# A change to a kernel

A Trainium2 kernel in raw Bass. Each change is traced through the code before it is run; then its result is given, and at the end why.

## The inputs

From the reference program:

~~~python
kernel_name = 'mk_audio_tower_d1_tok_audfeat512_r4_428c8b'
~~~

The reference program's inputs, by name, type and shape:

~~~text
x: float32 [16, 512, 128]
L0_tok_W0: float32 [128, 1024]
L0_tok_b0: float32 [128]
L0_tok_pos0: float32 [1, 127, 128]
L0_tok_W1: float32 [128, 2048]
L0_tok_b1: float32 [128]
L0_tok_pos1: float32 [1, 63, 128]
L0_tok_W2: float32 [128, 4096]
L0_tok_b2: float32 [128]
L0_tok_pos2: float32 [1, 31, 128]
L0_tok_scale_emb: float32 [3, 128]
L0_attn_w_qkv: float32 [384, 128]
L0_attn_w_agg: float32 [128, 128]
L0_attn_b_agg: float32 [128]
L0_ffn_expert_weights: float32 [1024, 2]
L0_ffn_expert_indices: int32 [1024, 2]
L0_ffn_w1: float32 [8, 128, 512]
L0_ffn_w2: float32 [8, 512, 128]
~~~

## The kernel

This version passes the check below. Parts that the changes do not touch are left out, as marked.

~~~python
from contextlib import ExitStack
import concourse.bass as bass
from concourse import mybir
F32 = mybir.dt.float32
F32R = mybir.dt.float32r
I32 = mybir.dt.int32
U32 = mybir.dt.uint32
ALU = mybir.AluOpType
ACT = mybir.ActivationFunctionType
AX_X = mybir.AxisListType.X
P = 128
BATCH, CTX = 16, 512
# ... lines 13 to 15 left out
N = sum(N_SCALE)
N0 = 104
N1 = N - N0
TILE_N = (N0, N1)
NE = N + 1
NB = -(-N // 32)
TAPS = sum(PATCHES)
# ... lines 23 to 28 left out
PHASES = 4
T_FFN, TOP_K, EXPERTS, FFN = 1024, 2, 8, 512
FC = FFN // P
N_TILES = T_FFN * TOP_K // P + EXPERTS - 1
FFN_B = -(-T_FFN // N)
FJ = 2 * FFN_B
COLS = FJ * TOP_K
def ffn_rows(b, t):
    return max(0, min(TILE_N[t], T_FFN - N * b - N0 * t))
FFN_TILES = [(b, t) for b in range(FFN_B) for t in range(2) if ffn_rows(b, t)]
def table(b, t):
    return FFN_B * t + b
ROW = 132
ID, WEIGHT = P, P + 1
NO_TOKEN = 4096.0
E0 = 7
ROUND_TILES = (3, 3, 3, 3, 3, 3, 3, 2)
ROUNDS = len(ROUND_TILES)
ROUND = max(ROUND_TILES)
TILES_BEFORE = [sum(ROUND_TILES[:n]) for n in range(ROUNDS + 1)]
assert TILES_BEFORE[-1] == N_TILES
WT_PARTS = ((0, 2), (2, 4), (4, 6), (6, 8), (8, 16), (16, 24), (24, 32), (32, 40), (40, 48), (48, 56))
X_SUBS = (2, 2)
X_PARTS = (tuple((0, 0, ph, ph + 1) for ph in range(PHASES))
           + tuple((g, sub, ph, ph + 2) for g, sub in ((0, 1), (1, 0), (1, 1)) for ph in (0, 2)))
def unit(scale, g, b0, nb):
    return scale, g, ((0, N_SCALE[scale], b0, nb),)
# ... lines 56 to 64 left out
LAST_ZEROS = (3, 3)
FIRSTS = (0, 1, 2, 0)
SECOND = (1, 2, 0, 1)
C_IDENT, C_TRI, C_ONES, C_IOTA = 0, P, 2 * P, 3 * P
C_THR = C_IOTA + COLS * EXPERTS
C_LT = C_THR + P
C_TILE = C_LT + 64
C_IDS = C_TILE + N_TILES * EXPERTS
C_SEL = C_IDS + COLS
C_FREE = C_SEL + 2 * P
C_END = C_FREE + 1
def piece_cols(piece):
    return piece[1] * piece[3]
def tap_at(scale, c):
    return c % PHASES * 2 + c // PHASES if scale == 0 else TAP_AT[scale] + c
def steps_of(u):
    scale, g, pieces = UNITS[u]
    if u == 0:
        return [(u, k, i, c) for ph in range(PHASES) for k in range(3) for c in (ph, ph + PHASES)
                for i in range(len(pieces))]
# ... lines 85 to 87 left out
def unit_ends():
    ends, at = {}, 0
    for c in sorted(PLAN):
        for half in range(2):
            much = sum(PLAN[c][3:] if half else PLAN[c][:3])
            for s in LEFT[at:at + much]:
                if s == steps_of(s[0])[-1]:
                    assert s is LEFT[at + much - 1], (c, half, s)
                    ends[(c, half)] = s[0]
            at += much
    assert at == len(LEFT), (at, len(LEFT))
# ... lines 99 to 103 left out
def x_parts_for(g, piece, taps):
    first, n, b0, nb = piece
    size = GROUP // X_SUBS[g]
    subs = range(b0 // size, (b0 + nb - 1) // size + 1)
# ... lines 108 to 110 left out
def build(nc, x0, x1, wt, pos, bias, wqkv, wagg, bagg, consts, ew, ei, w1, w2, z0, out):
    with ExitStack() as ctx:
        def sb(name, shape, dt=F32):
            return ctx.enter_context(nc.sbuf_tensor(name, shape, dt))
        def sem(name):
            return ctx.enter_context(nc.semaphore(name))
# ... lines 117 to 122 left out
        c_sb = sb("c_sb", [P, C_END])
# ... lines 124 to 141 left out
        probs = sb("probs", [P, 2, HALF, 2, NE])
        o_raw = sb("o_raw", [P, 2, NB, 32])
        warm = {ACT.Exp: sb("warm_exp", [P, 1]), ACT.Gelu: sb("warm_gelu", [P, 1])}
        o_tok = sb("o_tok", [P, 2, NB, 32])
        rden = sb("rden", [P, 2, NB])
        o_sb = sb("o_sb", [P, NB, 2, DH])
# ... lines 148 to 157 stand in the diff
        lt_t = sb("lt_t", [P, EXPERTS, EXPERTS])
        base_e = sb("base_e", [P, EXPERTS])
        end_e = sb("end_e", [P, EXPERTS])
        base_s = sb("base_s", [P, EXPERTS])
        slot_f = sb("slot_f", [P, COLS])
        slot_u = sb("slot_u", [P, COLS], U32)
        te_f = sb("te_f", [P, N_TILES])
        te_i = sb("te_i", [P, N_TILES], I32)
        zero = sb("zero", [P, P])
        zs0 = sb("zs0", [P, ROUND, ROW])
        slot_w = sb("slot_w", [P, N_TILES])
# ... lines 169 to 172 left out
        z2 = sb("z2", [P, 2, 2, TOP_K, ROW])
        with nc.sbuf_tensor("counts", [P, 2, COLS, EXPERTS], F32) as counts, \
                nc.sbuf_tensor("onehot", [P, COLS, EXPERTS], F32) as onehot, \
                nc.sbuf_tensor("ahead0", [P, 16 + COLS, EXPERTS], F32) as ahead0, \
                nc.sbuf_tensor("ahead1", [P, 16 + COLS, EXPERTS], F32) as ahead1, \
                nc.sbuf_tensor("rank", [P, COLS, EXPERTS], F32) as rank, \
                nc.sbuf_tensor("cmp_t", [P, EXPERTS, 16], F32) as cmp_t, \
                nc.sbuf_tensor("te_t", [P, N_TILES, EXPERTS], F32) as te_t:
            pass
        ahead = (ahead0, ahead1)
        h1k = sb("h1k", [P, FFN_B, 2, P])
# ... lines 184 to 199 left out
        x_raw, x_hi, x_lo = (x_raw0, x_raw1), (x_hi0, x_hi1), (x_lo0, x_lo1)
        w1_sb = sb("w1_sb", [P, EXPERTS, FFN])
        w2_sb = sb("w2_sb", [P, EXPERTS, FC, P])
        w1_now = sb("w1_now", [P, ROUND, FFN])
        w2_now = sb("w2_now", [P, ROUND, FC, P])
        hidT = sb("hidT", [P, ROUND, FC, P])
# ... lines 206 to 211 stand in the diff
        m_ps = ctx.enter_context(nc.psum_tensor("m_ps", [P, 3, 512], F32))
        e_ps = ctx.enter_context(nc.psum_tensor("e_ps", [P, 512], F32))
        last_probs = w1_sb[:].rearrange("p e f -> p (e f)")[:, 0:2 * HALF * 2 * NE].rearrange(
            "p (b t u n) -> p b t u n", b=2, t=HALF, u=2)
        def q_hi(b):
            return pair_a[:, b % 2, :, 0]
# ... lines 218 to 221 left out
        def k_b(b):
            return pair_b[:, b % 2, :, 0]
        def qk_ps():
            return m_ps[:, 0, 0:2 * N].rearrange("p (w n) -> p w n", w=2)
        def agg_bank(b):
            return e_ps[:, 2 * P:4 * P] if b == BATCH - 2 else m_ps[:, 0, 2 * P:4 * P]
# ... lines 228 to 234 stand in the diff
        idx_in, ew_in = sem("idx_in"), sem("ew_in")
        x_in = [sem(f"x_in{m}") for m in range(len(X_PARTS))]
        wt_in = [sem(f"wt_in{s}") for s in range(len(WT_PARTS))]
        w1_in, w2_in = sem("w1_in"), sem("w2_in")
        zero_set, z_cleared = sem("zero_set"), sem("z_cleared")
        pads_set, psum_set = sem("pads_set"), sem("psum_set")
        consts_r = sem("consts_r")
# ... lines 242 to 258 left out
        agg_done, h1_ready = sem("agg_done"), sem("h1_ready")
        stored = [sem(f"stored{i}") for i in range(2)]
# ... lines 261 to 264 left out
        eps2_added, rstd2_ready, z2_ready = sem("eps2_added"), sem("rstd2_ready"), sem("z2_ready")
        z2_twice, idx_ready, slot_w_ready = sem("z2_twice"), sem("idx_ready"), sem("slot_w_ready")
        scattered = [sem(f"scattered{i}") for i in range(2)]
        zs_turned, zsT_ready = sem("zs_turned"), sem("zsT_ready")
        zs_in = [sem(f"zs_in{i}") for i in range(2)]
        w1_ready, w2_ready, hid_done, hidT_ready = sem("w1_ready"), sem("w2_ready"), sem("hid_done"), sem("hidT_ready")
# ... lines 271 to 277 stand in the diff
            def load_wt(n):
                lo, hi = WT_PARTS[n]
                sp.dma_start(w_raw[:, lo:hi], wt[:, lo:hi]).then_inc(wt_in[n], 16)
            def load_x(m):
                g, sub, p0, p1 = X_PARTS[m]
                sp.dma_start(x_raw[g][:, sub, p0:p1], x_of[g][:, sub, p0:p1]).then_inc(x_in[m], 16)
# ... lines 284 to 291 left out
            sp.dma_start(comb[:], pos).then_inc(small_in, 16)
            sp.dma_start(bias_sb[:], bias).then_inc(small_in, 16)
            sp.dma_start(ei_sb[:], ei).then_inc(idx_in, 16)
            sp.dma_start(c_sb[:], consts).then_inc(consts_in, 16)
            sp.dma_start(wqkv_sb[:].rearrange("p w n -> p (w n)"), wqkv.rearrange("p w n -> p (w n)")).then_inc(wqkv_in, 16)
            sp.dma_start(bagg_sb[:], bagg).then_inc(agg_in, 16)
            sp.dma_start(wagg_sb[:], wagg).then_inc(agg_in, 16)
# ... lines 299 to 302 left out
            sp.dma_start(ew_sb[:], ew).then_inc(ew_in, 16)
            sp.dma_start(z_dram, z0).then_inc(z_cleared, 16)
            def load_experts(lo, hi):
                sp.wait_ge(tok_done, units_for(GROUP - 1))
                sp.dma_start(w1_sb[:, lo:hi], w1[lo:hi].rearrange("e h f -> h e f")).then_inc(w1_in, 16)
                sp.dma_start(w2_sb[:, lo:hi], w2[lo:hi].rearrange("e (c p) d -> p e c d", p=P)).then_inc(w2_in, 16)
            def place(b, pair, odd, u, parts):
                half = HALF * DH
                to, of = pair[odd:P:2, b % 2, u], qk[half * u:half * (u + 1), parts]
                sp.dma_start(to.bitcast(F32), of.bitcast(F32)).then_inc(qk_placed[b % 2], 16)
            def place_qk(b):
                sp.wait_ge(qk_hi_ready, b + 1)
                if b < 2:
                    sp.wait_ge(units_set, 2)
                else:
                    sp.wait_ge(s2_done, 2 * b - 2)
                for u in range(2):
                    place(b, pair_a, 0, u, slice(0, 2))
                sp.wait_ge(qk_lo_ready, b + 1)
                for u in range(2):
                    place(b, pair_a, 1, u, slice(0, 4, 3))
# ... lines 324 to 333 stand in the diff
                if b == BATCH - 1:
                    return
                sp.dma_start(out[b][N0:N, :], h1[0:N1, b % 2, 1, :]).then_inc(stored[b % 2], 16)
            def load_zs(n):
                if n == 1:
                    sp.wait_ge(tok_done, len(UNITS))
                elif n >= 2:
                    sp.wait_ge(zs_turned, n - 1)
                    sp.wait_ge(idx_ready, n - 1)
                    sp.wait_ge(slot_w_ready, n - 1)
                sp.dma_start(zs[n % 2][:, 0:ROUND_TILES[n], :],
                             z_dram[TILES_BEFORE[n] * P:TILES_BEFORE[n + 1] * P, :].rearrange("(i p) d -> p i d", p=P)
                             ).then_inc(zs_in[n % 2], 16)
            for c in range(-1, BATCH + 1):
# ... lines 348 to 350 left out
                if 1 <= c <= EXPERTS // 2:
                    load_experts(2 * c - 2, 2 * c)
                if n == -1:
                    for i in range(2):
                        sp.wait_ge(scattered[i], 16 * TOP_K * len([b for b, t in FFN_TILES if b % 2 == i]))
                    load_zs(0)
# ... lines 357 to 371 stand in the diff
            g = nc.gpsimd
            g.memset(zero[:], 0.0).then_inc(zero_set, 1)
            g.memset(eps_t[:], EPS)
            g.memset(mhalf_t[:], -0.5)
            g.memset(qk[:, :, N:NE].bitcast(F32), 0.0)
            g.memset(q_max[:, :, N:NE].bitcast(F32), 0.0)
# ... lines 378 to 384 left out
            def stage1(b):
# ... lines 386 to 388 left out
                g.tensor_tensor(var_eps[:], mv[:, :, 1], eps_t[:], ALU.add).then_inc(eps_added, 1)
                pool.wait_ge(eps_added, b + 1)
                g.tensor_tensor(rstd[:], var_eps[:], mhalf_t[:], ALU.pow).then_inc(rstd_ready, 1)
            def keep_h(b):
                pool.wait_ge(z_ready, b * 2 + 2)
                if b > 3:
                    pool.wait_ge(h1_ready, b - 3)
                g.tensor_tensor(hb[:, b % 4], h_sb[:], bagg_sb[:].unsqueeze(1).to_broadcast([P, 2, P]),
                                ALU.add).then_inc(hb_ready, 1)
            def ffn_rstd(b):
                pool.wait_ge(mv2_ready, 2 * b + 2)
                g.tensor_tensor(var_eps2[:], mv2[:, :, 1], eps_t[:], ALU.add).then_inc(eps2_added, 1)
                pool.wait_ge(eps2_added, b + 1)
                g.tensor_tensor(rstd2[:], var_eps2[:], mhalf_t[:], ALU.pow).then_inc(rstd2_ready, 1)
            def two_rows(b):
                pool.wait_ge(z2_ready, 2 * b + 2)
# ... lines 405 to 414 stand in the diff
                pool.wait_ge(z2_twice, 3 * b + 3)
            def scatter(b, t, k):
                n, col = ffn_rows(b, t), table(b, t) * TOP_K + k
                g.indirect_dma_start(
                    z_dram, bass.IndirectOffsetOnAxis(ap=slot_u[0:n, col:col + 1], axis=0),
                    z2[0:n, b % 2, t, k, :], None).then_inc(scattered[b % 2], 16)
            def lo_x(m):
# ... lines 422 to 424 left out
                g.tensor_tensor(x_lo[g_][:, sub, p0:p1], x_raw[g_][:, sub, p0:p1],
                                x_hi[g_][:, sub, p0:p1].bitcast(F32), ALU.subtract).then_inc(x_lo_ready, 1)
# ... lines 427 to 430 left out
            def scatter_y(n, i):
                if not (0 <= n < ROUNDS and i < ROUND_TILES[n]):
                    return
                if n == ROUNDS - 1:
                    pool.wait_ge(y_last, i + 1)
                else:
# ... lines 437 to 452 stand in the diff
                for i in range(lo, min(hi, ROUND_TILES[n])):
                    e = pool.value_load(te_i[0:1, TILES_BEFORE[n] + i:TILES_BEFORE[n] + i + 1],
                                        min_val=0, max_val=EXPERTS - 1)
                    if n:
                        pool.wait_ge(hid_done, TILES_BEFORE[n - 1] + i + 1)
                    g.tensor_copy(w1_now[:, i, :],
                                  w1_sb[:, bass.ds(e, 1), :].rearrange("p a f -> p (a f)")).then_inc(w1_ready, 1)
            def fetch_w2(n):
                if not 0 <= n < ROUNDS:
                    return
                for i in range(ROUND_TILES[n]):
                    e = pool.value_load(te_i[0:1, TILES_BEFORE[n] + i:TILES_BEFORE[n] + i + 1],
# ... lines 465 to 467 left out
                    g.tensor_copy(w2_now[:, i].rearrange("p c d -> p (c d)"),
                                  w2_sb[:, bass.ds(e, 1), :, :].rearrange("p a c d -> p (a c d)")).then_inc(w2_ready, 1)
            for c in range(-2, BATCH):
# ... lines 471 to 476 left out
                if 0 <= b - 1 < FFN_B - 1:
# ... lines 478 to 482 left out
                if 0 <= b < FFN_B:
# ... lines 484 to 490 left out
                    if b == FFN_B - 1:
# ... lines 492 to 502 left out
                if b == FFN_B - 1:
# ... lines 504 to 512 left out
                    second_scores(c, 1)
                scatter_y(n - 1, 2)
                if n >= 0 and c + 2 < BATCH:
                    keep_h(c + 2)
                if 0 <= b < FFN_B - 1:
                    second_scores(c, 1)
# ... lines 519 to 524 stand in the diff
            def h_copy(b):
                act.wait_ge(h_turned, b + 1)
                if b:
                    act.wait_ge(hb_ready, b)
                    act.wait_ge(z_ready, 2 * b)
                s.copy(h_sb[:], m_ps[:, 1, 0:2 * P].rearrange("p (t d) -> p t d", t=2)).then_inc(h_ready, 1)
# ... lines 531 to 546 left out
            def exps(b, blk):
                n = TILE_N[blk]
# ... lines 549 to 562 left out
            def weigh_y(n):
# ... lines 564 to 566 left out
                if n >= 2:
                    act.wait_ge(y_out[n % 2], 16 * sum(ROUND_TILES[n % 2:n:2]))
                act.wait_ge(slot_w_ready, n + 1)
                for i in range(ROUND_TILES[n]):
                    at = TILES_BEFORE[n] + i
                    s.activation(y_sb[:, n % 2, i, :], e_ps[:, i * P:(i + 1) * P], ACT.Copy,
                                 scale=slot_w[:, at:at + 1]).then_inc(y_ready, 1)
            def last_y(i):
                n, at = ROUNDS - 1, TILES_BEFORE[ROUNDS - 1] + i
                act.wait_ge(y_done, ROUNDS)
                if i == 0:
                    act.wait_ge(y_out[n % 2], 16 * sum(ROUND_TILES[n % 2:n:2]))
                    act.wait_ge(slot_w_ready, n + 1)
                s.activation(y_sb[:, n % 2, i, :], e_ps[:, i * P:(i + 1) * P], ACT.Copy,
                             scale=slot_w[:, at:at + 1]).then_inc(y_last, 1)
            def last_exps(b):
                act.wait_ge(w1_ready, N_TILES)
                for i, (banks, f, blk) in enumerate(zip(SECOND, (0, 0, 1, 1), (0, 1, 0, 1))):
                    n = TILE_N[blk]
# ... lines 586 to 590 left out
            def gelu(n, i):
                if not (0 <= n < ROUNDS and i < ROUND_TILES[n]):
                    return
                act.wait_ge(hid_done, TILES_BEFORE[n] + i + 1)
                s.activation(hidT[:, i].rearrange("p c s -> p (c s)"), e_ps[:] if i % 2 else m_ps[:, 1, :],
                             ACT.Gelu).then_inc(hidT_ready, 1)
            def first_zsT_copy():
                act.wait_ge(zs_turned, 1)
                m = ROUND_TILES[0]
                s.copy(zsT[:, 0:m, :].rearrange("p i s -> p (i s)"), e_ps[:, 0:m * P]).then_inc(zsT_ready, 1)
            def load_table(func):
                s.activation(warm[func][:], c_sb[:, C_ONES:C_ONES + 1], func)
# ... lines 603 to 610 left out
            def counts_copy():
                act.wait_ge(counted, 2)
                s.copy(counts[:].rearrange("p a c e -> p (a c e)"),
                       s_ps[:, 3, 0:2 * COLS * EXPERTS]).then_inc(counts_ready, 1)
# ... lines 615 to 630 left out
            for c in range(-2, BATCH):
# ... lines 632 to 658 left out
                elif 0 <= c + 1 < BATCH:
# ... lines 660 to 678 left out
            act.wait_ge(h1_ready, BATCH + 1)
            s.dma_start(out[BATCH - 1][N0:N, :], h1[0:N1, (BATCH - 1) % 2, 1, :]).then_inc(stored[(BATCH - 1) % 2], 16)
        @block.vector
        def _(dve):
            v = nc.vector
            v.memset(m_ps[:], 0.0).then_inc(psum_set, 1)
            def hT_evac(u):
# ... lines 686 to 688 left out
                at = 0
                for i, (first, n, b0, nb) in enumerate(pieces):
# ... lines 691 to 693 left out
                    ps = bank[:, at:at + n * nb].rearrange("p (s n b) -> p s b n", s=subs, n=n)
                    at += n * nb
                    ins = v.tensor_tensor(
                        hT[:, g, b0:b0 + nb, a:a + n].rearrange("p (s b) n -> p s b n", s=subs), ps,
                        comb[:, a:a + n].unsqueeze(1).unsqueeze(1).to_broadcast([P, subs, nb // subs, n]),
                        ALU.add)
                ins.then_inc(hT_ready, 1)
            def lo_w(n):
                lo, hi = WT_PARTS[n]
                dve.wait_ge(w_hi_ready, n + 1)
                v.tensor_tensor(w_lo[:, lo:hi], w_raw[:, lo:hi], w_hi[:, lo:hi].bitcast(F32),
                                ALU.subtract).then_inc(w_lo_ready, 1)
            def lo_x(m):
                g, sub, p0, p1 = X_PARTS[m]
                dve.wait_ge(x_hi_ready, m + 1)
                v.tensor_tensor(x_lo[g][:, sub, p0:p1], x_raw[g][:, sub, p0:p1],
                                x_hi[g][:, sub, p0:p1].bitcast(F32), ALU.subtract).then_inc(x_lo_ready, 1)
            steps = [0]
            def link(ins):
                steps[0] += 1
                ins.then_inc(route, 1)
                dve.wait_ge(route, steps[0])
            def prepare_consts():
                dve.wait_ge(consts_in, 16)
                v.tensor_copy(ident_r[:], ident).then_inc(consts_r, 1)
            def prepare_comb():
                dve.wait_ge(small_in, 32)
                for i in range(3):
                    cs = comb[:, N_AT[i]:N_AT[i] + N_SCALE[i]]
                    v.tensor_scalar(cs, cs, bias_sb[:, i:i + 1], bias_sb[:, 3 + i:4 + i], ALU.add,
                                    ALU.add).then_inc(comb_ready, 1)
# ... lines 725 to 727 left out
            def route_onehot():
                dve.wait_ge(idx_in, 16)
                link(v.tensor_copy(ei_f[:], ei_sb[:].rearrange("p j k -> p (j k)")))
                v.tensor_tensor(onehot[:], ei_f[:].unsqueeze(2).to_broadcast([P, COLS, EXPERTS]),
                                c_sb[:, C_IOTA:C_IOTA + COLS * EXPERTS].rearrange("p (c e) -> p c e", e=EXPERTS),
                                ALU.is_equal).then_inc(onehot_ready, 1)
            def route_ahead():
                dve.wait_ge(counts_ready, 1)
                link(v.tensor_copy(ahead[0][:, 16:], counts[:, 0]))
                at = 0
                for d in (1, 2, 4, 8, 16):
                    link(v.tensor_tensor(ahead[1 - at][:, 16:], ahead[at][:, 16:],
                                         ahead[at][:, 16 - d:16 + COLS - d], ALU.add))
                    at = 1 - at
            def route_tiles():
                total = ahead[1][:, 15 + COLS, :]
                link(v.tensor_tensor(cmp_t[:], total.unsqueeze(2).to_broadcast([P, EXPERTS, 16]),
                                     c_sb[:, C_THR:C_THR + P].rearrange("p (e m) -> p e m", m=16), ALU.is_gt))
                link(v.tensor_reduce(tiles_e[:], cmp_t[:], AX_X, ALU.add))
                link(v.tensor_tensor(lt_t[:], tiles_e[:].unsqueeze(1).to_broadcast([P, EXPERTS, EXPERTS]),
                                     c_sb[:, C_LT:C_LT + 64].rearrange("p (e f) -> p e f", f=EXPERTS), ALU.mult))
                link(v.tensor_reduce(base_e[:], lt_t[:], AX_X, ALU.add))
# ... lines 750 to 766 stand in the diff
                v.tensor_tensor(te_t[:], end_e[:].unsqueeze(1).to_broadcast([P, N_TILES, EXPERTS]),
                                c_sb[:, C_TILE:C_TILE + N_TILES * EXPERTS].rearrange("p (i e) -> p i e", e=EXPERTS),
                                ALU.is_le)
                link(v.tensor_tensor(rank[:], rank[:], onehot[:], ALU.mult))
                v.tensor_reduce(te_f[:], te_t[:], AX_X, ALU.add)
                link(v.tensor_reduce(slot_f[:], rank[:], AX_X, ALU.add))
# ... lines 773 to 785 left out
            def ln_z(b):
                dve.wait_ge(rstd_ready, b + 1)
                for t in range(2):
                    v.tensor_scalar(z_sb[:, t, :], h_sb[:, t, :], mv[:, t, 0:1], rstd[:, t:t + 1],
                                    ALU.subtract, ALU.mult).then_inc(z_ready, 1)
            def set_units():
                dve.wait_ge(pads_set, 1)
                for u in range(2):
                    v.tensor_copy(pair_b[:, :, u, 0, 0:N],
                                  c_sb[:, C_SEL + P * u:C_SEL + P * u + 1].unsqueeze(1).to_broadcast([P, 2, N])
                                  ).then_inc(units_set, 1)
            def qk_low(b):
# ... lines 798 to 800 left out
                v.tensor_tensor(qk[:, 2:4, 0:N], qk_ps(), qk[:, 0:2, 0:N].bitcast(F32),
                                ALU.subtract).then_inc(qk_lo_ready, 1)
# ... lines 803 to 808 left out
            def maxima(b, blk):
                n = TILE_N[blk]
                dve.wait_ge(s1_done, 2 * b + blk + 1)
                for f in range(2):
                    src = s_ps[0:n, 2 * f:2 * f + 2, 0:2 * NE].rearrange("p t (u n) -> p t u n", u=2)[:, :, :, 0:N]
                    v.tensor_reduce(nmax[0:n, blk, 2 * f:2 * f + 2, MAX_ROW[0]:MAX_ROW[1] + 1:2], src, AX_X, ALU.max,
                                    negate=True).then_inc(max_ready, 1)
            def last_maxima(b):
                for i, (banks, f, blk) in enumerate(zip(FIRSTS, (0, 0, 1, 1), (0, 1, 0, 1))):
                    n = TILE_N[blk]
                    dve.wait_ge(s1_done, 2 * b + i + 1)
                    src = pair_of(banks)[0:n, :, 0:2 * NE].rearrange("p t (u n) -> p t u n", u=2)[:, :, :, 0:N]
                    v.tensor_reduce(nmax[0:n, blk, 2 * f:2 * f + 2, MAX_ROW[0]:MAX_ROW[1] + 1:2], src, AX_X, ALU.max,
                                    negate=True).then_inc(max_ready, 1)
            def take_max(b):
                dve.wait_ge(max_placed, b + 1)
                dve.wait_ge(qk_placed[b % 2], 16 * PLACES * (b // 2 + 1))
                v.tensor_tensor(q_max[:, :, 0:N], q_lo(b)[:, :, 0:N].bitcast(F32),
                                m_ps[:, 2, 0:N].unsqueeze(1).to_broadcast([P, 2, N]), ALU.add).then_inc(max_in, 1)
# ... lines 828 to 834 left out
            def norm(b):
# ... lines 836 to 838 left out
                v.tensor_tensor(o_sb[:].rearrange("p j r d -> p r j d"), o_tok[:, :, :, 0:DH],
                                rden[:].unsqueeze(3).to_broadcast([P, 2, NB, DH]), ALU.mult).then_inc(o_ready, 1)
# ... lines 841 to 844 left out
            def residual(b):
                dve.wait_ge(agg_done, b + 1)
                dve.wait_ge(hb_ready, b + 1)
                if b < FFN_B:
                    dst = h1k[:, b]
                else:
                    dst = h1[:, b % 2]
                    if b - 2 >= FFN_B:
                        dve.wait_ge(stored[b % 2], 32 * ((b - FFN_B) // 2))
                if b < BATCH - 2:
                    dve.wait_ge(v_done, b + 3)
                v.tensor_tensor(dst, agg_bank(b).rearrange("p (t d) -> p t d", t=2), hb[:, b % 4], ALU.add).then_inc(h1_ready, 1)
            def last_pads(b):
# ... lines 858 to 863 stand in the diff
                    v.transpose(o_tok[:, r].rearrange("p j i -> p (j i)"), m_ps[:, r, 0:32 * NB]).then_inc(o_tok_ready, 1)
                    dve.wait_ge(o_tok_ready, b + 1 + r)
                    v.reciprocal(rden[:, r], o_tok[:, r, :, DH]).then_inc(rden_ready, 1)
                    dve.wait_ge(rden_ready, b + 1 + r)
                    v.tensor_tensor(o_sb[:, :, r, :], o_tok[:, r, :, 0:DH],
                                    rden[:, r].unsqueeze(2).to_broadcast([P, NB, DH]), ALU.mult).then_inc(o_ready, 1)
# ... lines 870 to 872 left out
            def last_residual(b):
                dve.wait_ge(stored[b % 2], 32 * ((b - FFN_B) // 2))
                for t in range(2):
                    n = TILE_N[t]
                    dve.wait_ge(agg_done, b + 1 + t)
                    v.tensor_tensor(h1[0:n, b % 2, t, :], s_ps[0:n, t, 0:P], hb[0:n, b % 4, t, :],
                                    ALU.add).then_inc(h1_ready, 1)
            def ffn_stats(b):
                dve.wait_ge(h1_ready, b + 1)
                for t in range(2):
                    v.bn_stats(stats2[:, t, :], h1k[:, b, t, :]).then_inc(stats2_ready, 1)
# ... lines 884 to 886 left out
            def ffn_z(b):
                dve.wait_ge(rstd2_ready, b + 1)
                if b >= 2:
                    dve.wait_ge(scattered[b % 2], 16 * TOP_K * 2 * (b // 2))
                for t in range(2):
                    v.tensor_scalar(z2[:, b % 2, t, 0, 0:P], h1k[:, b, t, :], mv2[:, t, 0:1], rstd2[:, t:t + 1],
                                    ALU.subtract, ALU.mult).then_inc(z2_ready, 1)
            def zsT_evac(n):
                if not 0 <= n < ROUNDS:
                    return
                m = ROUND_TILES[n]
                dve.wait_ge(zs_turned, n + 1)
                if n:
                    v.tensor_copy(zsT[:, 0:m, :].rearrange("p i s -> p (i s)"), e_ps[:, 0:m * P]).then_inc(zsT_ready, 1)
                v.tensor_copy(slot_w[:, TILES_BEFORE[n]:TILES_BEFORE[n + 1]], zs[n % 2][:, 0:m, WEIGHT]).then_inc(slot_w_ready, 1)
                v.tensor_scalar(idx_u[:, TILES_BEFORE[n]:TILES_BEFORE[n + 1]], zs[n % 2][:, 0:m, ID], c_sb[:, C_FREE:C_FREE + 1], None,
                                ALU.min).then_inc(idx_ready, 1)
            for m in range(PHASES):
                lo_x(m)
                lo_w(m)
            lo_w(4)
            lo_w(5)
            lo_x(4)
            lo_x(5)
            for n in range(6, len(WT_PARTS)):
                lo_w(n)
# ... lines 913 to 921 left out
            for c in range(-2, BATCH + 1):
# ... lines 923 to 927 left out
                elif 0 <= c < BATCH:
                    maxima(c, 0)
                if c == 0:
                    v_copy(0)
                if 0 <= c - 2 < FFN_B:
                    ffn_z(c - 2)
                if 0 < n < ROUNDS:
                    turn(c - 1)
# ... lines 936 to 941 stand in the diff
                    continue
                if c == BATCH - 1:
                    nmaxT_copy(c)
                elif c >= -1:
                    qk_low(c + 1)
# ... lines 947 to 956 left out
                if c == BATCH - 1:
                    last_pads(c)
                if c - 1 >= 0:
                    norm(c - 1)
                if n >= 0 and c + 2 < BATCH:
# ... lines 962 to 969 stand in the diff
                    ln_z(c + 2)
                if c == -2:
                    route_ends()
                if n == 2:
                    v.tensor_copy(sel_r[:].rearrange("p u n -> p (u n)"), c_sb[:, C_SEL:C_FREE]).then_inc(consts_r, 1)
                if 0 < c + 1 < BATCH:
                    v_copy(c + 1)
                if 0 <= c - 1 < BATCH - 2:
                    residual(c - 1)
                if c + 2 < BATCH and n > 0:
                    ln_z(c + 2)
                if 0 <= c - 1 < FFN_B:
                    ffn_stats(c - 1)
        @block.tensor
        def _(pe):
            def tok(u, k, i, c):
# ... lines 986 to 991 left out
                first, n, b0, nb = pieces[i]
                st, t = PATCHES[scale] // 2, tap_at(scale, c)
                size = GROUP // X_SUBS[g]
                s0, subs = b0 // size, max(1, nb // size)
# ... lines 996 to 998 left out
                at = sum(piece_cols(p) for p in pieces[:i])
                bank = s_ps[:, u] if u <= FIRST else e_ps
                ms = slice(m0, m0 + (n - 1) * step + 1, step)
                if subs == 1:
                    dst = bank[:, at:at + n * nb].rearrange("p (n b) -> p n b", n=n)
                    src = x_part[:, s0, c % PHASES, ms, :]
                else:
                    dst = bank[:, at:at + n * nb].rearrange("p (s n b) -> p s n b", s=subs, n=n)
                    src = x_part[:, s0:s0 + subs, c % PHASES, ms, :]
                at_piece = [s for s in steps_of(u) if u == 0 or s[2] == i]
                mm = pe.matmul(dst, w_part[:, t, :], src,
# ... lines 1010 to 1012 left out
            def tok_waits(u, k, i, c):
                scale, g, pieces = UNITS[u]
                taps = (c,) if u == 0 else range(PATCHES[scale])
                if k == 0:
                    if u == FIRST:
                        pe.wait_ge(counts_ready, 1)
                    elif i == 0 and u > FIRST + 1:
                        pe.wait_ge(hT_ready, u)
                    pe.wait_ge(x_hi_ready, x_parts_for(g, pieces[i], taps))
                elif k == 1:
# ... lines 1023 to 1035 left out
            def h_turn(b):
# ... lines 1037 to 1040 left out
                if 0 <= n < ROUNDS:
                    pe.wait_ge(hidT_ready, TILES_BEFORE[n] + (ROUND_TILES[n] - 1) // 2 * 2 + 1)
                h = hT[:, b // GROUP, b % GROUP]
                pe.transpose(m_ps[0:N0, 1, 0:P], h[:, 0:N0], ident)
                pe.transpose(m_ps[0:N1, 1, P:2 * P], h[:, N0:N], ident).then_inc(h_turned, 1)
            def z_turn(b):
                pe.wait_ge(z_ready, b * 2 + 2)
                pe.transpose(m_ps[:, 2, 0:N0], z_sb[0:N0, 0, :], ident[0:N0, 0:N0])
                pe.transpose(m_ps[:, 2, N0:N], z_sb[0:N1, 1, :], ident[0:N1, 0:N1]).then_inc(z_turned, 1)
            def project_qk(b):
# ... lines 1051 to 1053 left out
                elif b == 1:
# ... lines 1055 to 1058 left out
            def project_v(b):
                pe.wait_ge(qk_lo_ready, b + 1)
                pe.matmul(m_ps[0:N0, 0, 0:P], zT[:, 0:N0], wqkv_sb[:, 2, :], start=True, stop=True)
                pe.matmul(m_ps[0:N1, 0, P:2 * P], zT[:, N0:N], wqkv_sb[:, 2, :], start=True,
                          stop=True).then_inc(v_done, 1)
            def four(dst, a, b, blk, u, start, stop, heads=range(HALF)):
                n = TILE_N[blk]
                for i, t in enumerate(heads):
                    rs = slice(32 * t, 32 * t + 32)
                    mm = pe.matmul(dst[0:n, i, u * NE:(u + 1) * NE], a[rs, u, N0 * blk:N0 * blk + n],
# ... lines 1069 to 1083 left out
            def s1_pair(b, i):
# ... lines 1085 to 1088 left out
                elif i == 1:
                    pe.wait_ge(probs_ready, 4 * b)
                elif i == 2:
                    pe.wait_ge(h1_ready, b - 1)
                    pe.wait_ge(hidT_ready, N_TILES - 1)
# ... lines 1094 to 1100 left out
            def place_pair(b, f):
                pe.wait_ge(max_ready, 4 * b + 2 + 2 * f)
                if f == 0:
                    pe.wait_ge(y_last, ROUND_TILES[-1])
                for blk in range(2):
                    n = TILE_N[blk]
                    w = N0 if blk == 0 else NE - N0
                    mm = pe.matmul(e_ps[64 * f:64 * f + 64, N0 * blk:N0 * blk + w],
# ... lines 1109 to 1121 left out
            def s2_pair_maxima(b, i):
                f, blk = divmod(i, 2)
                n, dst = TILE_N[blk], pair_of(SECOND[i])
# ... lines 1125 to 1128 left out
                pe.wait_ge(consts_r, 2)
                for u in range(2):
                    for t in range(2):
                        rs = slice(32 * (2 * f + t), 32 * (2 * f + t) + 32)
                        mm = pe.matmul(dst[0:n, t, u * NE:(u + 1) * NE], sel_r[rs, u, 0:n], nmaxT[rs, :],
                                       start=False, stop=(u == 1))
                mm.then_inc(s2_done, 1)
            def place_max(b):
                pe.wait_ge(max_ready, b * 4 + 4)
                pe.wait_ge(zT_ready, b + 2)
                for blk in range(2):
                    n = TILE_N[blk]
                    w = N0 if blk == 0 else NE - N0
                    mm = pe.matmul(m_ps[:, 2, N0 * blk:N0 * blk + w], nmax[0:n, blk].rearrange("p t r -> p (t r)"),
# ... lines 1143 to 1155 left out
            def pv(b, rs=range(2)):
                pe.wait_ge(probs_ready, b * 4 + 4)
                pe.wait_ge(v_ready, b + 2)
                if b:
                    pe.wait_ge(h1_ready, b)
                for r in rs:
                    for blk in range(2):
                        n = TILE_N[blk]
# ... lines 1164 to 1169 left out
            def last_pv(b, blk):
# ... lines 1171 to 1174 left out
                n = TILE_N[blk]
# ... lines 1176 to 1181 left out
            def aggregate(b):
# ... lines 1183 to 1189 left out
                pe.matmul(bank[0:N0, 0:P], o_T[:, 0:N0], wagg_sb[:], start=True, stop=True)
                pe.matmul(bank[0:N1, P:2 * P], o_T[:, N0:N], wagg_sb[:], start=True, stop=True).then_inc(agg_done, 1)
            def last_aggregate(b):
                pe.wait_ge(oT_ready, b + 1)
                pe.wait_ge(probs_ready, 4 * b + 4)
                pe.matmul(s_ps[0:N0, 0, 0:P], o_T[:, 0:N0], wagg_sb[:], start=True, stop=True).then_inc(agg_done, 1)
                pe.matmul(s_ps[0:N1, 1, 0:P], o_T[:, N0:N], wagg_sb[:], start=True, stop=True).then_inc(agg_done, 1)
            def zs_turn(n):
# ... lines 1198 to 1200 left out
                if n:
                    pe.wait_ge(hidT_ready, TILES_BEFORE[n - 1] + 2)
# ... lines 1203 to 1205 left out
                for i in range(ROUND_TILES[n]):
                    mm = pe.transpose(e_ps[:, i * P:(i + 1) * P], zs[n % 2][:, i, 0:P], ident)
                mm.then_inc(zs_turned, 1)
            def hidden(n, i):
                if not (0 <= n < ROUNDS and i < ROUND_TILES[n]):
                    return
                pe.wait_ge(zsT_ready, n + 1)
                pe.wait_ge(w1_ready, TILES_BEFORE[n] + i + 1)
                if i == 0:
                    pe.wait_ge(h_ready, min(E0 + n + 2, BATCH))
                elif i == 1:
                    if n:
                        pe.wait_ge(y_ready, TILES_BEFORE[n])
                else:
                    pe.wait_ge(hidT_ready, TILES_BEFORE[n] + i - 1)
# ... lines 1221 to 1224 left out
            def down(n, lo, hi):
                if not 0 <= n < ROUNDS:
                    return
                for i in range(lo, min(hi, ROUND_TILES[n])):
                    pe.wait_ge(w2_ready, TILES_BEFORE[n] + i + 1)
                    if i == 0:
                        pe.wait_ge(hidT_ready, TILES_BEFORE[n + 1])
# ... lines 1232 to 1236 left out
                    if i == ROUND_TILES[n] - 1:
# ... lines 1238 to 1241 left out
            for u in range(FIRST):
                for s in steps_of(u):
                    if s[3] == 0 or u == 0:
                        tok_waits(*s)
                        if u == 2 and s[1:3] == (2, 0):
                            pe.wait_ge(consts_in, 16)
                            pe.wait_ge(onehot_ready, 1)
                            oh, cols = onehot[:].rearrange("p c e -> p (c e)"), COLS * EXPERTS
                            for i, at in enumerate((C_ONES, C_TRI)):
                                pe.matmul(s_ps[:, 3, i * cols:(i + 1) * cols], c_sb[:, at:at + P], oh,
                                          start=True, stop=True).then_inc(counted, 1)
                    tok(*s)
            pe.wait_ge(consts_r, 1)
# ... lines 1255 to 1333 left out
def constants(np):
    c = np.zeros((P, C_END), np.float32)
    c[:, C_IDENT:C_IDENT + P] = np.eye(P)
    c[:, C_TRI:C_TRI + P] = np.triu(np.ones((P, P)), 1)
    c[:, C_ONES:C_ONES + P] = 1.0
    c[:, C_IOTA:C_IOTA + COLS * EXPERTS] = np.tile(np.arange(EXPERTS), COLS)
    c[:, C_THR:C_THR + P] = np.tile(np.arange(16) * P, EXPERTS)
    c[:, C_LT:C_LT + 64] = np.tril(np.ones((EXPERTS, EXPERTS)), -1).reshape(-1)
    c[:, C_TILE:C_TILE + N_TILES * EXPERTS] = np.repeat(np.arange(N_TILES), EXPERTS)
# ... lines 1343 to 1350 stand in the diff
    return c
def by_table(np, a, rest):
    out = np.full((P, FJ, TOP_K), rest, a.dtype)
    for b, t in FFN_TILES:
        n, at = ffn_rows(b, t), N * b + N0 * t
        out[0:n, table(b, t)] = a[at:at + n]
    return out
def free_slots(np):
    rows = np.zeros((N_TILES * P, ROW), np.float32)
    rows[:, ID] = NO_TOKEN
    return rows
def kernel(**inputs):
    import numpy as np
    import concourse.bacc as bacc
    from concourse.bass_utils import run_bass_kernel_spmd
    a = {k: np.asarray(v) for k, v in inputs.items()}
    xt = a["x"].transpose(2, 0, 1).reshape(P, GROUPS, GROUP, CTX)
    arrays = {
        **{f"x{g}": xt[:, g].reshape(P, X_SUBS[g], GROUP // X_SUBS[g], CTX // PHASES, PHASES).transpose(0, 1, 4, 3, 2)
           for g in range(GROUPS)},
        "wt": np.concatenate([a[f"L0_tok_W{i}"].reshape(P, p, P).transpose(2, 1, 0)
                              [:, sorted(range(p), key=lambda c, i=i: tap_at(i, c))]
                              for i, p in enumerate(PATCHES)], axis=1),
        "pos": np.concatenate([a[f"L0_tok_pos{i}"][0] for i in range(3)], axis=0).T,
        "bias": np.stack([a[f"L0_tok_b{i}"] for i in range(3)]
                         + [a["L0_tok_scale_emb"][i] for i in range(3)], axis=1),
        "wqkv": a["L0_attn_w_qkv"].T.reshape(P, 3, P),
        "wagg": a["L0_attn_w_agg"].T.reshape(2, HALF, DH, P).transpose(1, 0, 2, 3).reshape(P, P),
        "bagg": np.broadcast_to(a["L0_attn_b_agg"][None, :], (P, P)),
        "consts": constants(np),
        "ew": by_table(np, a["L0_ffn_expert_weights"], 0),
        "ei": by_table(np, a["L0_ffn_expert_indices"], EXPERTS),
        "w1": a["L0_ffn_w1"],
        "w2": a["L0_ffn_w2"],
        "z0": free_slots(np),
    }
    arrays = {k: np.ascontiguousarray(v) for k, v in arrays.items()}
    nc = bacc.Bacc("TRN2", target_bir_lowering=False, num_devices=1)
    aps = [nc.dram_tensor(k, v.shape, mybir.dt.from_np(v.dtype), kind="ExternalInput").ap() for k, v in arrays.items()]
    out = nc.dram_tensor("out", (BATCH, N, P), F32, kind="ExternalOutput").ap()
# ... lines 1391 to 1393 left out
~~~

## The check

Each version is built for the chip and then run in the instruction-level simulator with its race detector on. The run must end, and the outputs must be finite and agree with the reference within bounds. A version can fail by a data race, a semaphore race, a deadlock, NaN or inf, wrong values, a read of memory that it has not written, or a refusal by the build. The simulator fills memory that was never written with NaN and refuses most reads of bytes that still belong to an earlier tile.

## Change 1, to the kernel above

~~~diff
--- before.py
+++ after.py
@@ -148,10 +148,6 @@
         o_T = sb("o_T", [P, NB * 32])
         ew_sb = sb("ew_sb", [P, FJ, TOP_K])
         idx_u = sb("idx_u", [P, N_TILES], U32)
-        ids_t = sb("ids_t", [P, FJ, TOP_K])
-        same = sb("same", [P, FJ])
-        same_id = sb("same_id", [P, FJ])
-        same_w = sb("same_w", [P, FJ])
         ei_sb = sb("ei_sb", [P, FJ, TOP_K], I32)
         ei_f = sb("ei_f", [P, COLS])
         tiles_e = sb("tiles_e", [P, EXPERTS])
@@ -206,6 +202,7 @@
         zsT = sb("zsT", [P, ROUND, P])
         y_sb = sb("y_sb", [P, 2, ROUND, P])
         zs = (zs0, sb("zs1", [P, ROUND, ROW]))
+        y_back = sb("y_back", [P, FFN_B, 2, TOP_K, P])
         nmaxT = sb("nmaxT", [P, NE], F32R)
         sel_r = sb("sel_r", [P, 2, P], F32R)
         s_ps = ctx.enter_context(nc.psum_tensor("s_ps", [P, 4, 512], F32))
@@ -228,7 +225,7 @@
         def pair_of(banks):
             return m_ps[:, 1:3] if banks == 2 else s_ps[:, 2 * banks:2 * banks + 2]
         z_dram = nc.dram_tensor("z_slots", (N_TILES * P, ROW), F32, kind="Internal").ap()
-        rows = out.rearrange("b n d -> (b n) d")
+        y_dram = nc.dram_tensor("y_rows", (N * FFN_B * TOP_K, P), F32, kind="Internal").ap()
         ident = c_sb[:, C_IDENT:C_IDENT + P]
         consts_in, small_in = sem("consts_in"), sem("small_in")
         wqkv_in, agg_in = sem("wqkv_in"), sem("agg_in")
@@ -271,7 +268,9 @@
         y_done, y_ready = sem("y_done"), sem("y_ready")
         y_last = sem("y_last")
         y_out = [sem(f"y_out{i}") for i in range(2)]
-        first_stored, pairs_ready = sem("first_stored"), sem("pairs_ready")
+        y_back_in = [sem(f"y_back_in{i}") for i in range(2)]
+        y_summed = [sem(f"y_summed{i}") for i in range(2)]
+        first_stored = sem("first_stored")
         block = ctx.enter_context(nc.Block())
         @block.sync
         def _(sp):
@@ -324,10 +323,21 @@
                 if b:
                     for u in range(2):
                         place(b, pair_b, 0, u, slice(1, 3))
-            def store_h1k(b):
-                sp.wait_ge(h1_ready, b + 1)
-                sp.dma_start(out[b][0:N0, :], h1k[0:N0, b, 0, :]).then_inc(first_stored, 16)
-                sp.dma_start(out[b][N0:N, :], h1k[0:N1, b, 1, :]).then_inc(first_stored, 16)
+            def load_y(t):
+                whole = FFN_B if t == 0 else FFN_B - 1
+                n = TILE_N[t]
+                src = y_dram[0:N * TOP_K * whole, :].rearrange("(b n k) d -> n b k d", b=whole, k=TOP_K)
+                sp.dma_start(y_back[0:n, 0:whole, t], src[N0 * t:N0 * t + n]).then_inc(y_back_in[t], 16)
+            def load_last_y():
+                at, n = TOP_K * (N * (FFN_B - 1) + N0), ffn_rows(FFN_B - 1, 1)
+                sp.dma_start(y_back[0:n, FFN_B - 1, 1],
+                             y_dram[at:at + TOP_K * n, :].rearrange("(n k) d -> n k d", k=TOP_K)
+                             ).then_inc(y_back_in[1], 16)
+            def store_h1k(t):
+                n = TILE_N[t]
+                sp.wait_ge(y_summed[t], 2 if t == 0 else 4)
+                sp.dma_start(out[0:FFN_B, N0 * t:N0 * t + n, :].rearrange("b n d -> n b d"),
+                             h1k[0:n, :, t, :]).then_inc(first_stored, 16)
             def store_h1(b):
                 sp.wait_ge(h1_ready, b + 1)
                 sp.dma_start(out[b][0:N0, :], h1[0:N0, b % 2, 0, :]).then_inc(stored[b % 2], 16)
@@ -357,15 +367,20 @@
                     load_zs(1)
                 if 0 <= n < ROUNDS - 2:
                     load_zs(n + 2)
-                if 0 < c <= FFN_B:
-                    store_h1k(c - 1)
                 if FFN_B < c < BATCH - 1:
                     store_h1(c - 1)
                 elif c == BATCH:
+                    for i in range(2):
+                        sp.wait_ge(y_out[i], 16 * sum(ROUND_TILES[i::2]))
+                    load_y(0)
+                    load_y(1)
+                    load_last_y()
+                    store_h1k(0)
+                    store_h1k(1)
                     store_h1(c - 2)
                     store_h1(c - 1)
+            sp.wait_ge(first_stored, 32)
             for i in range(2):
-                sp.wait_ge(y_out[i], 16 * sum(ROUND_TILES[i::2]))
                 sp.wait_ge(stored[i], 32 * len([b for b in range(FFN_B, BATCH) if b % 2 == i]))
         @block.gpsimd
         def _(pool):
@@ -405,10 +420,10 @@
                 if b == 0:
                     pool.wait_ge(routed, 1)
                     pool.wait_ge(z_cleared, 16)
-                    pool.wait_ge(pairs_ready, 1)
+                    pool.wait_ge(ew_in, 16)
                 z = z2[:, b % 2]
                 g.tensor_copy(z[:, :, 1, 0:P], z[:, :, 0, 0:P]).then_inc(z2_twice, 1)
-                ids = ids_t[:].rearrange("p (t b) k -> p t b k", t=2)
+                ids = c_sb[:, C_IDS:C_IDS + COLS].rearrange("p (t b k) -> p t b k", t=2, k=TOP_K)
                 g.tensor_copy(z[:, :, :, ID], ids[:, :, b, :]).then_inc(z2_twice, 1)
                 weights = ew_sb[:].rearrange("p (t b) k -> p t b k", t=2)
                 g.tensor_copy(z[:, :, :, WEIGHT], weights[:, :, b, :]).then_inc(z2_twice, 1)
@@ -437,16 +452,15 @@
                     pool.wait_ge(y_ready, TILES_BEFORE[n] + i + 1)
                 if i == 0:
                     pool.wait_ge(idx_ready, n + 1)
-                if i:
-                    pool.wait_ge(y_out[n % 2], 16 * (sum(ROUND_TILES[n % 2:n:2]) + i))
-                elif n:
-                    pool.wait_ge(y_out[(n - 1) % 2], 16 * sum(ROUND_TILES[(n - 1) % 2:n:2]))
-                else:
-                    pool.wait_ge(first_stored, 32 * FFN_B)
-                    pool.wait_ge(stored[FFN_B % 2], 32)
                 at = TILES_BEFORE[n] + i
-                g.indirect_dma_start(rows, bass.IndirectOffsetOnAxis(ap=idx_u[:, at:at + 1], axis=0),
-                                     y_sb[:, n % 2, i, :], None, compute_op=ALU.add).then_inc(y_out[n % 2], 16)
+                g.indirect_dma_start(y_dram, bass.IndirectOffsetOnAxis(ap=idx_u[:, at:at + 1], axis=0),
+                                     y_sb[:, n % 2, i, :], None).then_inc(y_out[n % 2], 16)
+            def add_y(t, n, b0, b1):
+                y = y_back[0:n, b0:b1, t]
+                g.tensor_tensor(y[:, :, 0], y[:, :, 0], y[:, :, 1], ALU.add).then_inc(y_summed[t], 1)
+                pool.wait_ge(y_summed[t], 1 + 2 * (b0 > 0))
+                g.tensor_tensor(h1k[0:n, b0:b1, t], h1k[0:n, b0:b1, t], y[:, :, 0], ALU.add).then_inc(y_summed[t], 1)
+                pool.wait_ge(y_summed[t], 2 + 2 * (b0 > 0))
             def fetch_w1(n, lo, hi):
                 if not 0 <= n < ROUNDS:
                     return
@@ -519,6 +533,9 @@
                     scatter(b, 1, 0)
                 if 0 <= c - 1 < FFN_B:
                     ffn_rstd(c - 1)
+            pool.wait_ge(y_back_in[1], 32)
+            add_y(1, N1, 0, FFN_B - 1)
+            add_y(1, ffn_rows(FFN_B - 1, 1), FFN_B - 1, FFN_B)
         @block.scalar
         def _(act):
             s = nc.scalar
@@ -750,17 +767,6 @@
             def route_ends():
                 link(v.tensor_tensor(end_e[:], base_e[:], tiles_e[:], ALU.add))
                 link(v.tensor_scalar(base_s[:], base_e[:], float(P), None, ALU.mult))
-            def route_pairs():
-                dve.wait_ge(ew_in, 16)
-                ids = c_sb[:, C_IDS:C_IDS + COLS].rearrange("p (j k) -> p j k", k=TOP_K)
-                e = ei_f[:].rearrange("p (j k) -> p j k", k=TOP_K)
-                v.tensor_copy(ids_t[:], ids)
-                link(v.tensor_tensor(same[:], e[:, :, 0], e[:, :, 1], ALU.is_equal))
-                v.tensor_scalar(same_id[:], same[:], NO_TOKEN, None, ALU.mult)
-                link(v.tensor_tensor(same_w[:], same[:], ew_sb[:, :, 1], ALU.mult))
-                v.tensor_tensor(ew_sb[:, :, 0], ew_sb[:, :, 0], same_w[:], ALU.add)
-                link(v.tensor_tensor(ew_sb[:, :, 1], ew_sb[:, :, 1], same_w[:], ALU.subtract))
-                v.tensor_tensor(ids_t[:, :, 1], ids_t[:, :, 1], same_id[:], ALU.add).then_inc(pairs_ready, 1)
             def route_slots():
                 link(v.tensor_tensor(rank[:], ahead[1][:, 15:15 + COLS, :], counts[:, 1], ALU.add))
                 link(v.tensor_tensor(rank[:], rank[:], base_s[:].unsqueeze(1).to_broadcast([P, COLS, EXPERTS]), ALU.add))
@@ -858,6 +864,12 @@
                 dve.wait_ge(o_raw_ready, b)
                 dve.wait_ge(probs_ready, 4 * b + 2)
                 v.memset(m_ps[:, 0:2, N:32 * NB], 1.0).then_inc(pads_set, 1)
+            def add_first_y():
+                dve.wait_ge(y_back_in[0], 16)
+                y = y_back[0:N0, :, 0]
+                v.tensor_tensor(y[:, :, 0], y[:, :, 0], y[:, :, 1], ALU.add).then_inc(y_summed[0], 1)
+                dve.wait_ge(y_summed[0], 1)
+                v.tensor_tensor(h1k[0:N0, :, 0], h1k[0:N0, :, 0], y[:, :, 0], ALU.add).then_inc(y_summed[0], 1)
             def last_norm(b):
                 for r in range(2):
                     dve.wait_ge(pv_done, b + 1 + r)
@@ -936,6 +948,7 @@
                 if 0 <= c < BATCH - 1:
                     maxima(c, 1)
                 if c == BATCH:
+                    add_first_y()
                     last_norm(c - 1)
                     residual(c - 2)
                     last_residual(c - 1)
@@ -962,8 +975,6 @@
                     late_h_copy(c + 2)
                 if c + 2 < BATCH:
                     ln_stats(c + 2)
-                if c == -2:
-                    route_pairs()
                 if c == 0:
                     route_slots()
                 if c + 2 < BATCH and n <= 0:
@@ -1343,8 +1354,8 @@
     for b, t in FFN_TILES:
         token = N * b + N0 * t + np.arange(P)
         for k in range(TOP_K):
-            c[:, C_IDS + table(b, t) * TOP_K + k] = token
-    c[:, C_FREE] = FFN_B * N + np.arange(P)
+            c[:, C_IDS + table(b, t) * TOP_K + k] = TOP_K * token + k
+    c[:, C_FREE] = T_FFN * TOP_K + np.arange(P)
     for t in range(HALF):
         for u in range(2):
             c[32 * t + MAX_ROW[u], C_SEL + P * u:C_SEL + P * (u + 1)] = 1.0
~~~

### Trace

1. Hunks in order.
   - `ids_t`, `same`, `same_id`, `same_w` go. `y_back` [P, FFN_B, 2, TOP_K, P] comes after `zs1`.
   - `rows` (a view of `out`) becomes `y_dram`, N\*FFN_B\*TOP_K rows.
   - Semaphores: `pairs_ready` out; `y_back_in[2]` and `y_summed[2]` in.
   - SP: `load_y`, `load_last_y` and a new `store_h1k(t)`, all called at c == BATCH. The tail waits `first_stored` 32.
   - Pool: `two_rows` waits `ew_in` and reads ids from `c_sb`. `scatter_y` loses its order waits and `compute_op`. `add_y` runs at the end.
   - DVE: `route_pairs` out; `add_first_y` in at c == BATCH.
   - Constants: ids become 2\*token+k, and the free row is 2048+p.

2. Sizes. The scales are not printed. With 56 taps (8, 16, 32), stride patch/2 and CTX 512, the counts are 127+63+31, so N=221 and N1=117. FFN_B=5, COLS=20, N_TILES=23. `ffn_rows(4,0)`=104 and `ffn_rows(4,1)`=1024-884-104=36. `y_dram` has 2210 rows.

3. Are all indices in range and distinct? Tokens 0..1023 give rows 0..2047. A free slot holds 4096, and `ALU.min` with `c_sb[:, C_FREE]` gives 2048+p, at most 2175, below 2210. The min leaves real ids at or below 2047 alone. Each (token, k) has its own row, so a token with one expert twice also has two rows; the merging by `route_pairs` is not needed. These values are exact in fp32.

4. Do the ids reach the right columns? `table` is 5\*t+b and the column is table\*2+k. `"p (t b k) -> p t b k", t=2` then gives b=5, and `ids[:, :, b, :]` is [P,2,2], the shape of `z[:, :, :, ID]`. Pool has no direct wait on `consts_in` here, but `routed` comes from DVE after `dve.wait_ge(consts_in, 16)`, which orders it. `ew_sb` is now written only by its DMA, and `pool.wait_ge(ew_in, 16)` covers it.

5. Which rows do the loads read? t=0: whole=5, the source covers rows 0..2209, n 0..103, and the last row is 4\*442+207=1975. t=1: whole=4, rows 0..1767, n 104..220. Last piece: at=2\*(884+104)=1976, 36 tokens, so 1976..2047. Together they cover exactly the real rows, and no dump or unwritten row is read. The destination `y_back[0:n, 0:whole, t]` is [n,b,2,128], the same shape as the source. Partitions come from dim 0 on the SBUF side.

6. Are those rows landed? SP waits `y_out[i]` at 16\*sum: parity 0 has 3+3+3+3=12 tiles (192), parity 1 has 3+3+3+2=11 (176). These are all the increments, so the wait means every DMA is complete. The Trainium skill's DMA page says only the full count shows landed data; here the total is the full count for the group.

7. Does `y_sb` reuse survive the removed waits? `weigh_y(n)` waits `y_out[n%2]` at all earlier tiles of that parity: n=2 waits 48, n=4 waits 96, n=6 waits 144. Round n of that parity cannot be issued before `y_ready`, so no later increment fills the count. `last_y` for n=7 waits 16\*9=144. Sound.

8. Scatters are now unordered against each other. Real rows are disjoint, so plain writes do not conflict. Free slots are different: two tiles with free slots at the same partition both write row 2048+p. Rounds n and n-2 are ordered through step 7, but tiles within a round and rounds n, n-1 are not. Both values are the weight-zero product of zero rows, finite and equal, and step 5 shows nobody reads them. A value fault is excluded. Whether the detector tracks rows of an indirect destination is not printed. The `z_dram` scatters in the unchanged `scatter` also run unordered on one tensor, so whole-tensor bookkeeping would already object; those rows are distinct, however, so exact row bookkeeping stays open. This is a residual risk.

9. `add_first_y`: `dve.wait_ge(y_back_in[0], 16)` matches one load. y is [104,5,2,128]. The first add brings `y_summed[0]` to 1, it is waited, then the second add brings 2. SP waits 2. `h1k` was written by DVE, and `ffn_stats` waits `h1_ready`, so the read is ordered. Operands are SBUF, fp32, start partition 0.

10. `add_y`: Pool waits `y_back_in[1]` 32, the sum of both loads on that semaphore. First call, rows 0..116, b 0..3: waits 1, then 2. Second call, 36 rows, b=4: waits 3, then 4. SP waits 4. Pool against DVE on `h1k`: DVE's writes and stat reads precede `mv2_ready`, and its `ffn_z` reads precede `z2_ready`, both waited by Pool. The halves t=0 and t=1 are disjoint. Pool touches no PSUM here.

11. Stores: `h1k[0:n, :, t, :]` to `out[0:5]`, two DMAs, `first_stored` 32, and the tail waits 32. Rows 36..116 of b=4, t=1 carry the plain residual from `residual(4)`, which writes all partitions. Tokens past 1023 rightly get no FFN part. No other writer touches batches 0..4.

12. Deadlock? DVE at c == BATCH now blocks on all of `y_out`. The last y needs `y_last`, and `place_pair` for f == 0 waits `y_last` before the last maxima are placed, so that chain completes without `last_norm`. SP reaches c == BATCH after `store_h1(13)`. `last_residual(15)` needs `stored[1]` 32\*5=160: batches 5, 7, 9, 11, 13, all stored by SP at c ≤ 14. `residual(14)` needs 128 from 6, 8, 10, 12. SP's `store_h1k` waits depend only on adds that need the loads already issued. Pool finishes its scatters inside its loop before blocking. No cycle appears.

13. Removed waits: `scatter_y` waited on `first_stored` and `stored` because it accumulated onto `out`; it no longer touches `out`. The `route` counter in `link` is dynamic, so the removed links shift nothing. The last wait in `route_ends` stands.

14. Space and moved addresses. `y_back` adds 5\*2\*2\*128\*4=10240 bytes and 200 go. The total cannot be formed, because lines 184 to 199 are left out. `load_experts` waiting for `tok_done` and `load_zs(1)` waiting for all units suggest the expert buffers lie over token-phase buffers. Then `nmaxT` and `sel_r` move. `sel_r` is written at n == 2, after DVE met `zs_turned` for round 1, which follows `tok_done` for every unit; `nmaxT` is written at c == 15. Even in a reused area both come late enough.

15. Weighing. Indices, counts and ordering of everything read agree. The riskiest new access is the unordered indirect write into `y_dram`; for the rows that matter it is closed by the distinct ids and `sp.wait_ge(y_out[i], 16 * sum(ROUND_TILES[i::2]))`. What remains is a possible report on the shared dump rows, and behind it the unseen SBUF total. The forecast is a pass.

Verdict before the run: it passes the check (chance of passing: 72 in 100).

### Result

The version failed with a data race.

~~~text
RaceCondition: Single-core race (core 0)
WRITE(y_rows) without proper synchronization with prior op WRITE(y_rows) that updates y_out0 to 48, but this WRITE only waited on y_out0 >= 0. Both are SDMA packets (numbered per (queue, engine) ring, over the whole run, in the order their producers registered them): prior is packet #22 on SWDGE queue 0 (qPoolDynamic) engine 10; current is packet #24 on SWDGE queue 0 (qPoolDynamic) engine 10: same ring (engine 10), but no packet from #22 up to (not including) #24 carries DMB or WB, and a bit on the later packet itself orders nothing before it. Remedy: DMB or WB on the earlier packet (or one be [cut]
Prior Instruction I-795 :  PL DMACopy out=[dt.float32@y_rows_set:[[128, 2210], [1, 128]]] in=[dt.float32@y_sb_set+256:[[768, 128], [1, 128]], dt.uint32@idx_u_set+2:[[23, 128], [1, 1]], R[Pool_last_index_793]] queue=qPoolDynamic mode=Copy oob_is_err=True cce_op=AluOpType.bypass single_packet=False ant_dge_precooked=False  update:S[y_out0]+=16
Current Instruction I-894 :  PL DMACopy out=[dt.float32@y_rows_set:[[128, 2210], [1, 128]]] in=[dt.float32@y_sb_set+512:[[768, 128], [1, 128]], dt.uint32@idx_u_set+4:[[23, 128], [1, 1]], R[Pool_last_index_892]] queue=qPoolDynamic mode=Copy oob_is_err=True cce_op=AluOpType.bypass single_packet=False ant_dge_precooked=False  update:S[y_out1]+=16
~~~

## Trying a fix

Step 8 of the trace found this: dump rows 2048+p are shared. `idx_u_set+2`, adding 16 to `y_out0` for 48, is tile 2; `idx_u_set+4`, updating `y_out1`, is tile 4. Packets #22 and #24 lack DMB or WB; the remedy is cut. Each free slot needs its own row.

~~~diff
--- before.py
+++ after.py
@@ -226,5 +226,5 @@
             return m_ps[:, 1:3] if banks == 2 else s_ps[:, 2 * banks:2 * banks + 2]
         z_dram = nc.dram_tensor("z_slots", (N_TILES * P, ROW), F32, kind="Internal").ap()
-        y_dram = nc.dram_tensor("y_rows", (N * FFN_B * TOP_K, P), F32, kind="Internal").ap()
+        y_dram = nc.dram_tensor("y_rows", (T_FFN * TOP_K + N_TILES * P, P), F32, kind="Internal").ap()
         ident = c_sb[:, C_IDENT:C_IDENT + P]
         consts_in, small_in = sem("consts_in"), sem("small_in")
@@ -1356,5 +1356,5 @@
         for k in range(TOP_K):
             c[:, C_IDS + table(b, t) * TOP_K + k] = TOP_K * token + k
-    c[:, C_FREE] = T_FFN * TOP_K + np.arange(P)
+    c[:, C_FREE] = T_FFN * TOP_K + N_TILES * P - 1
     for t in range(HALF):
         for u in range(2):
@@ -1369,5 +1369,5 @@
 def free_slots(np):
     rows = np.zeros((N_TILES * P, ROW), np.float32)
-    rows[:, ID] = NO_TOKEN
+    rows[:, ID] = T_FFN * TOP_K + np.arange(N_TILES * P)
     return rows
 def kernel(**inputs):
~~~

Every free slot now carries its own row, 2048 to 4991, from `z0`; `ALU.min` with 4991 leaves all ids unchanged, and `y_dram` has 4992 rows. All scatter destinations become distinct, while the loads still read only real rows. No SBUF tile grows. The unordered real rows raised no report before tile 4, which suggests row-exact tracking. A later fault in the unrun loads, sums or moved buffers could still be hidden, so a pass is likely but not certain. Chance of passing: 82 in 100.

The patched version passed the check.

The pass confirms distinct rows cure the shared writes for this check; the patched version was not run on a chip. The scatters that were unordered still are. "Each free slot needs its own row" is stricter than the rule: scatters with a completion wait between them may share a row. `y_rows` grows from 2210 to 4992 rows, and the clamp at 4991 now changes no index. "Packets #22 and #24 lack DMB or WB" misreads the message: its range stops before #24, and it says only that a bit on the later packet would order nothing before it.

## Why change 1 failed

The rule is that two DMA writes to the same bytes must be ordered, as by a completion wait between them, even on one ring and even if nobody reads the bytes. The Trainium skill's DMA page agrees that a shared queue does not order one write's completion after another's. Before the change the dump rows, then in `out`, were also shared, but the chain of `y_out` waits protected them. A chip would likely be unharmed (not run): the dump rows receive zero-weighted values, and the loads stop at row 2047.

The trace in hindsight. Step 8 found the fault and left it as a residual risk: "Whether the detector tracks rows of an indirect destination is not printed." That the values are finite, equal and unread does not settle it, because the check fails any data race whatever the values. Its comparison with the `z_dram` scatters speaks only against whole-tensor bookkeeping; those rows are distinct, so it does not clear the dump rows, as the step admits.

Counting would have made the overlap certain. There are 23·128 − 2048 = 896 free slots on 128 dump rows, so some partition is free in at least 7 of the 23 tiles. The `weigh_y` and `last_y` waits order only rounds two or more apart, and 8 rounds hold at most 4 with no two adjacent or equal. Some pair on that row is therefore unordered.

Step 13 covered only `first_stored` and `stored` among the waits removed from `scatter_y`. It passed over `pool.wait_ge(y_out[n % 2], ...)` and `pool.wait_ge(y_out[(n - 1) % 2], ...)`, which had ordered the scatters with each other, although step 8 had already noted that this order was gone. Step 15 then ranked a pass above the one open race. The message confirms step 2's row count for `y_dram`.

To carry over. When a change drops the completion waits between indirect scatters, count the padding indices against the dump rows they map to; any row shared by two scatters that can be in flight together is a race for this check, even if nobody reads it.
